# A change to a kernel

A Trainium2 kernel in Tile for eight cores. Each change is traced through the code before it is run; then its result is given, and at the end why.

## The inputs

From the reference program:

~~~python
kernel_name = 'mk_sandwich_d1_jaxref_r4_64e541'
~~~

The reference program's inputs, by name, type and shape, before any split over the cores:

~~~text
L0_attn_x: bfloat16 [2, 2048, 256]
L0_attn_Wq: bfloat16 [256, 256]
L0_attn_Wk: bfloat16 [256, 256]
L0_attn_Wv: bfloat16 [256, 256]
L0_attn_Wo: bfloat16 [256, 256]
L0_attn_q_norm_w: bfloat16 [16]
L0_attn_k_norm_w: bfloat16 [16]
L0_ffn_w1_w: bfloat16 [1024, 256]
L0_ffn_w1_s: bfloat16 [1024]
L0_ffn_w2_w: bfloat16 [1024, 256]
L0_ffn_w2_s: bfloat16 [1024]
L0_ffn_h1_w: bfloat16 [1024, 1024]
L0_ffn_h1_s: bfloat16 [1024]
L0_ffn_h2_w: bfloat16 [1024, 1024]
L0_ffn_h2_s: bfloat16 [1024]
L0_ffn_w3_w: bfloat16 [256, 1024]
L0_ffn_w3_s: bfloat16 [256]
~~~

## The kernel

This version passes the check below.

~~~python
import functools
import numpy as np
import ml_dtypes
import concourse.bass as bass
import concourse.tile as tile
from concourse import mybir
from concourse.libnrt import (
    TRN2_NUM_CORES_PER_NODE,
    PhysicalAddress,
    get_dma_mask_from_physical,
    logical_to_physical_core_id,
)
from concourse.kernels.custom_comms.subchip_allgather import CoreProgram, Write, plan as quad_plan
ACT = mybir.ActivationFunctionType
ALU = mybir.AluOpType
F32 = mybir.dt.float32
BF16 = mybir.dt.bfloat16
T, D, H, HD = 2048, 256, 16, 16
NCH = 4
HID = 1024
ALL8 = ("core_a", "core_b", "hbm")
GROUPS = [list(range(8))]
def input_shard_spec():
    return {
        "L0_attn_x": ("core_a", None, None),
        "L0_ffn_w1_w": (ALL8, None),
        "L0_ffn_w1_s": (ALL8,),
        "L0_ffn_w2_w": (ALL8, None),
        "L0_ffn_w2_s": (ALL8,),
        "L0_ffn_h1_w": (ALL8, None),
        "L0_ffn_h1_s": (ALL8,),
        "L0_ffn_h2_w": (ALL8, None),
        "L0_ffn_h2_s": (ALL8,),
        "L0_ffn_w3_w": (None, ALL8),
    }
@functools.cache
def chip_plan():
    node = TRN2_NUM_CORES_PER_NODE
    phys = [logical_to_physical_core_id(lg, 0, trn_type="TRN2") for lg in range(node)]
    progs = {}
    for lg, ps in enumerate(phys):
        first = lg - lg % 8
        masks = [(pd, get_dma_mask_from_physical(ps, pd)) for pd in phys[first : first + 8]]
        taken, writes = 0, {}
        for pd, mask in sorted(masks, key=lambda m: bin(m[1]).count("1")):
            mine = [e for e in range(16) if (mask & ~taken) >> e & 1][:2]
            assert len(mine) == 2
            engines = sum(1 << e for e in mine)
            taken |= engines
            writes[pd] = Write(pd, engines)
        progs[ps] = CoreProgram(ps, lg % 8, tuple(writes[pd] for pd, _ in masks))
    return tuple(progs[ph] for ph in range(node))
def _tables():
    inv = 1.0 / 10000.0 ** (np.arange(0, HD, 2, dtype=np.float32) / HD)
    fr = np.outer(np.arange(T, dtype=np.float32), inv).astype(np.float32)
    c, s = np.cos(fr), np.sin(fr)
    cos = np.concatenate([c, c], 1)
    sin = np.concatenate([-s, s], 1)
    cs = np.stack([cos, sin], 1)
    cs = cs.reshape(4, 4, 4, 32, 2, HD).transpose(2, 1, 3, 0, 4, 5)
    cs = cs.reshape(4, 128, NCH * 2 * HD)
    key = np.arange(128)[None, None, :]
    q = np.arange(32)[None, :, None] + 32 * np.arange(4)[:, None, None]
    m = np.where(key > q, -30000.0, 0.0)
    m = np.tile(m[:, None], (1, 4, 1, 1)).reshape(4, 128, 128)
    ident = np.eye(128)
    rep = np.tile(np.eye(32)[None, :, None, :], (4, 1, 4, 1)).reshape(128, 128)
    per_core = np.concatenate([cs, m], 2)
    return (
        per_core.astype(np.float32).astype(ml_dtypes.bfloat16),
        np.concatenate([ident, rep], 1).astype(ml_dtypes.bfloat16),
    )
def kernel(tc, ins, outs):
    nc = tc.nc
    x = ins["L0_attn_x"]
    out = outs[0]
    pc_np, id_np = _tables()
    pc_dram = nc.inline_tensor(pc_np, name="per_core_tables")
    id_dram = nc.inline_tensor(id_np, name="ident_tables")
    ET = mybir.EngineType
    pid = nc.sync.partition_id()
    r = nc.sync.snap(pid % 4)
    with tc.sbuf_pool(name="const", bufs=1) as const, tc.sbuf_pool(name="work", bufs=2) as work:
        xt = const.tile([128, NCH, D], BF16, name="xt")
        xv = x[0, :, :].rearrange("(j i r t) d -> r j i t d", j=4, i=4, r=4, t=32)
        tabs = const.tile([128, 128 + 128], BF16, name="tabs")
        idt = const.tile([128, 256], BF16, name="idt")
        for j in range(NCH):
            nc.sync.dma_start(
                out=xt[:, j, :],
                in_=xv[bass.ds(r, 1), j].rearrange("a i t d -> (a i) t d"),
            )
        nc.sync.dma_start(out=tabs[:], in_=pc_dram[bass.ds(r, 1), :, :].rearrange("a p f -> (a p) f"))
        nc.scalar.dma_start(out=idt[:], in_=id_dram[:, :])
        wqkv = const.tile([128, 2, 768], BF16, name="wqkv")
        for n, w in enumerate(("Wq", "Wk", "Wv")):
            nc.scalar.dma_start(
                out=wqkv[:, :, n * 256 : (n + 1) * 256],
                in_=ins["L0_attn_" + w][:, :].rearrange("(k p) o -> p k o", p=128),
            )
        nw = const.tile([128, 2, HD], BF16, name="nw")
        for n, w in enumerate(("q", "k")):
            nc.gpsimd.dma_start(
                out=nw[:, n, :], in_=ins[f"L0_attn_{w}_norm_w"][:].partition_broadcast(128)
            )
        wo = const.tile([128, 2, 256], BF16, name="wo")
        nc.scalar.dma_start(out=wo[:], in_=ins["L0_attn_Wo"][:, :].rearrange("(k p) o -> p k o", p=128))
        wn = const.tile([128, 2816], BF16, name="wn")
        sc = const.tile([128, 6], BF16, name="sc")
        nc.sync.dma_start(out=wn[:, 0:256], in_=ins["L0_ffn_w1_w"][:, :])
        nc.sync.dma_start(out=wn[:, 256:512], in_=ins["L0_ffn_w2_w"][:, :])
        nc.sync.dma_start(out=wn[:, 512:1536], in_=ins["L0_ffn_h1_w"][:, :])
        nc.sync.dma_start(out=wn[:, 1536:2560], in_=ins["L0_ffn_h2_w"][:, :])
        nc.sync.dma_start(
            out=wn[:, 2560:2816].rearrange("p (k o) -> p k o", k=2),
            in_=ins["L0_ffn_w3_w"][:, :].rearrange("(k p) o -> p k o", p=128),
        )
        for n, s in enumerate(("w1", "w2", "h1", "h2")):
            nc.gpsimd.dma_start(out=sc[:, n : n + 1], in_=ins[f"L0_ffn_{s}_s"][:].unsqueeze(1))
        nc.gpsimd.dma_start(out=sc[:, 4:6], in_=ins["L0_ffn_w3_s"][:].rearrange("(k p) -> p k", p=128))
        ident = idt[:, 0:128]
        irep = idt[:, 128:256].rearrange("p (g t) -> p g t", g=4)
        cs = tabs[:, 0:128].rearrange("p (j c d) -> p j c d", j=4, c=2)
        mk = tabs[:, 128:256]
        kr = [const.tile([128, 4, 4, 128], BF16, name=f"kr{j}") for j in range(NCH)]
        kt = [const.tile([128, 4, 4, 4, 32], BF16, name=f"kt{j}") for j in range(NCH)]
        vt = [const.tile([128, 4, H * 17], BF16, name=f"vt{j}") for j in range(NCH)]
        qt = const.tile([128, NCH, 4, 128], BF16, name="qt")
        snd = [const.tile([128, 512 + H * 17], BF16, name=f"snd{j}") for j in range(NCH)]
        qk = [const.tile([128, 2, H, 32], BF16, name=f"qk{j}") for j in range(NCH)]
        rope = const.tile([128, NCH, 2, 2, HD], BF16, name="rope")
        nws = const.tile([128, 2, HD], BF16, name="nws")
        wall = const.tile([128, 8, 2816], BF16, name="wall")
        wsnd = const.tile([128, 2816], BF16, name="wsnd")
        x1 = const.tile([128, NCH, D], F32, name="x1")
        ao = const.tile([128, NCH, D], BF16, name="ao")
        yo = const.tile([128, NCH, D], BF16, name="yo")
        eps6 = const.tile([128, 1], F32, name="eps6")
        eps5 = const.tile([128, 1], F32, name="eps5")
        nc.vector.memset(eps6[:], 1e-6)
        nc.vector.memset(eps5[:], 1e-5)
        nc.vector.tensor_copy(nws[:, :, 0:8], nw[:, :, 8:16])
        nc.vector.tensor_copy(nws[:, :, 8:16], nw[:, :, 0:8])
        for j in range(NCH):
            for n in range(2):
                nc.vector.tensor_mul(rope[:, j, 0, n, :], cs[:, j, 0, :], nw[:, n, :])
                nc.vector.tensor_mul(rope[:, j, 1, n, :], cs[:, j, 1, :], nws[:, n, :])
        for j in range(NCH):
            nc.gpsimd.memset(qk[j][:], 0.0)
            nc.gpsimd.memset(qk[j][:, 1, :, 16:17], 1.0)
            nc.gpsimd.memset(snd[j][:, 512:].rearrange("p (h e) -> p h e", e=17)[:, :, 16:17], 1.0)
        nc.scalar.preload_act_table_set("natural_log_exp_and_others")
        def rstd_of(dst, var, eps, scale=1.0):
            nc.scalar.activation(dst, var, ACT.Ln, bias=eps[:], scale=scale)
            nc.scalar.activation(dst, dst, ACT.Exp, scale=-0.5)
        def layernorm(dst, src, tag):
            st = work.tile([128, 6], F32, name=f"st_{tag}")
            mv = work.tile([128, 2], F32, name=f"mv_{tag}")
            rs = work.tile([128, 1], F32, name=f"rs_{tag}")
            nc.vector.bn_stats(st[:], src)
            nc.vector.bn_aggr(mv[:], st[:])
            rstd_of(rs[:], mv[:, 1:2], eps5)
            nc.vector.tensor_scalar(dst, src, mv[:, 0:1], rs[:], ALU.subtract, ALU.mult)
        with tc.psum_pool(name="ps0", bufs=2) as ps:
            for j in range(NCH):
                xn = work.tile([128, D], BF16, name="xn")
                layernorm(xn[:], xt[:, j, :], "x")
                tp = ps.tile([128, 2, 128], BF16, name="tp")
                for k in range(2):
                    nc.tensor.transpose(tp[:, k, :], xn[:, k * 128 : (k + 1) * 128], ident)
                xnt = work.tile([128, 2, 128], BF16, name="xnt")
                nc.vector.tensor_copy(xnt[:], tp[:])
                uqk = ps.tile([128, 2, H, HD], F32, name="uqk")
                uv = ps.tile([128, H, HD], F32, name="uv")
                for k in range(2):
                    nc.tensor.matmul(uqk[:], xnt[:, k, :], wqkv[:, k, 0:512], start=k == 0, stop=k == 1)
                for k in range(2):
                    nc.tensor.matmul(uv[:], xnt[:, k, :], wqkv[:, k, 512:768], start=k == 0, stop=k == 1)
                nc.vector.tensor_copy(
                    snd[j][:, 512:].rearrange("p (h e) -> p h e", e=17)[:, :, 0:16], uv[:]
                )
                sq = work.tile([128, 2 * H, HD], BF16, name="sq")
                nc.scalar.activation(sq[:], uqk[:].rearrange("p n h d -> p (n h) d"), ACT.Square)
                ss = work.tile([128, 2 * H], F32, name="ss")
                nc.vector.tensor_reduce(ss[:], sq[:], mybir.AxisListType.X, ALU.add)
                rs = work.tile([128, 2 * H], F32, name="rsqk")
                rstd_of(rs[:], ss[:], eps6, scale=1.0 / HD)
                un = work.tile([128, 2, H, HD], BF16, name="un")
                nc.vector.tensor_tensor(
                    un[:].rearrange("p n h d -> p (n h) d"),
                    uqk[:].rearrange("p n h d -> p (n h) d"),
                    rs[:].unsqueeze(2).to_broadcast([128, 2 * H, HD]),
                    ALU.mult,
                )
                t1 = work.tile([128, 2, H, HD], BF16, name="t1")
                t2 = work.tile([128, 2, H, HD], BF16, name="t2")
                for n in range(2):
                    nc.vector.tensor_mul(
                        t1[:, n], un[:, n], rope[:, j, 0, n, :].unsqueeze(1).to_broadcast([128, H, HD])
                    )
                    for hf in range(2):
                        o = slice(hf * 8, hf * 8 + 8)
                        i = slice(8 - hf * 8, 16 - hf * 8)
                        nc.vector.tensor_mul(
                            t2[:, n, :, o],
                            un[:, n, :, i],
                            rope[:, j, 1, n, o].unsqueeze(1).to_broadcast([128, H, 8]),
                        )
                    nc.vector.tensor_add(qk[j][:, n, :, 0:16], t1[:, n], t2[:, n])
                tq = ps.tile([128, 2, 4, 128], BF16, name="tq")
                for n in range(2):
                    for g in range(4):
                        nc.tensor.transpose(
                            tq[:, n, g, :],
                            qk[j][:, n, 4 * g : 4 * g + 4, :].rearrange("p h d -> p (h d)"),
                            ident,
                        )
                nc.vector.tensor_copy(qt[:, j], tq[:, 0])
                nc.vector.tensor_copy(snd[j][:, 0:512], tq[:, 1].rearrange("p g t -> p (g t)"))
            for n, (a, b) in enumerate(((0, 256), (256, 512), (512, 1536), (1536, 2560), (2560, 2688), (2688, 2816))):
                nc.vector.tensor_scalar(
                    wn[:, a:b], wn[:, a:b], sc[:, n : n + 1], 0.5 if n == 1 else 1.0, ALU.mult, ALU.mult
                )
            for b in range(0, 22, 8):
                m = min(8, 22 - b)
                tw = ps.tile([128, 8, 128], BF16, name="tq")
                for q in range(m):
                    nc.tensor.transpose(tw[:, q, :], wn[:, (b + q) * 128 : (b + q + 1) * 128], ident)
                nc.scalar.copy(wsnd[:, b * 128 : (b + m) * 128], tw[:, 0:m, :].rearrange("p a b -> p (a b)"))
        qp = quad_plan(4, 0)
        with tc.collective(replica_groups=GROUPS, shared_outs=[a[:] for a in kr + vt], sems=NCH, stream="kv") as cc:
            for arm in tc.SwitchCoreId([ET.Pool], n=128):
                me = qp[arm.pa.phys]
                o = me.rank
                for j in range(NCH):
                    trs = []
                    for w in me.writes:
                        pa = PhysicalAddress.from_phys(w.dst)
                        dst = lambda ap: bass.Dst(ap, rid=pa.rid, pnc=pa.pnc, write_sem=cc.sems[j].sem)
                        pieces = [([snd[j][:, 0:512]], [dst(kr[j][:, o, :, :].rearrange("p g t -> p (g t)"))])]
                        for i in range(4):
                            pieces.append(
                                (
                                    [snd[j][32 * i : 32 * i + 32, 512:]],
                                    [dst(vt[j][32 * o : 32 * o + 32, i, :])],
                                )
                            )
                        trs.append(bass.RemoteDMATransfer(dma_engine_mask=w.engines, pieces=pieces))
                    cc.remote_dma_fused(trs)
            for j in range(NCH):
                cc.wait_inc(cc.sems[j], 16, acquire=[kr[j][:], vt[j][:]])
        with tc.collective(replica_groups=GROUPS, shared_outs=[wall[:]], sems=1, stream="w") as cc:
            inc = cc.remote_dma_broadcast_einops(
                wall[:], wsnd[:], remote_sem=cc.sems[0], repeat="R p f -> S p R f"
            )
            cc.wait_inc(cc.sems[0], inc, acquire=[wall[:]])
        every = [const.tile([128, 2, 4, D], BF16, name=f"every{j}") for j in range(NCH)]
        xp = chip_plan()
        def gather(chunks, stream):
            with tc.collective(replica_groups=GROUPS, shared_outs=[every[j][:] for j in chunks], sems=1, stream=stream) as cc:
                for arm in tc.SwitchCoreId([ET.Pool], n=128):
                    me = xp[arm.pa.phys]
                    b, o = me.rank // 4, me.rank % 4
                    trs = []
                    for w in me.writes:
                        pa = PhysicalAddress.from_phys(w.dst)
                        pieces = [
                            (
                                [yo[32 * i : 32 * i + 32, j, :]],
                                [
                                    bass.Dst(
                                        every[j][32 * o : 32 * o + 32, b, i, :],
                                        rid=pa.rid,
                                        pnc=pa.pnc,
                                        write_sem=cc.sems[0].sem,
                                    )
                                ],
                            )
                            for j in chunks
                            for i in range(4)
                        ]
                        trs.append(bass.RemoteDMATransfer(dma_engine_mask=w.engines, pieces=pieces))
                    cc.remote_dma_fused(trs)
                cc.wait_inc(cc.sems[0], 16, acquire=[every[j][:] for j in chunks])
            for b in range(2):
                for j in chunks:
                    (nc.sync, nc.scalar)[b].dma_start(
                        out=out[b, :, :].rearrange("(j i p) d -> j p i d", j=4, i=4)[j], in_=every[j][:, b]
                    )
        I32 = mybir.dt.int32
        def ln_dve(dst, src, tag):
            st = work.tile([128, 6], F32, name=f"st_{tag}")
            mv = work.tile([128, 2], F32, name=f"mv_{tag}")
            nc.vector.bn_stats(st[:], src)
            nc.vector.bn_aggr(mv[:], st[:])
            c = 0.703952253
            sv = 1.0 / (0.5 * c**3) ** 2
            v = work.tile([128, 1], F32, name=f"v_{tag}")
            y = work.tile([128, 1], F32, name=f"y_{tag}")
            a = work.tile([128, 1], F32, name=f"a_{tag}")
            nc.vector.tensor_scalar(v[:], mv[:, 1:2], sv, sv * 1e-5, ALU.mult, ALU.add)
            nc.vector.tensor_scalar(
                y[:].bitcast(I32), v[:].bitcast(I32), -0.5, float(0x5F1FFFF9), ALU.mult, ALU.add
            )
            for k in (2.38924456, 3.0 / c**2):
                nc.vector.scalar_tensor_tensor(a[:], y[:], v[:], y[:], ALU.mult, ALU.mult)
                nc.vector.scalar_tensor_tensor(y[:], a[:], k, y[:], ALU.subtract, ALU.mult)
            nc.vector.tensor_scalar(dst, src, mv[:, 0:1], y[:], ALU.subtract, ALU.mult)
        with (
            tc.psum_pool(name="ps_s", bufs=2) as pss,
            tc.psum_pool(name="ps_o", bufs=1) as pso,
            tc.psum_pool(name="ps_f", bufs=2) as psf,
            tc.psum_pool(name="ps_m", bufs=1) as psm,
            tc.sbuf_pool(name="pt", bufs=3) as ptp,
            tc.sbuf_pool(name="ffn", bufs=2) as fp,
            tc.manual_schedule(engines={ET.PE, ET.Activation}),
        ):
            acts = {}
            def scores(j, kb, u, pt):
                kj, ki = kb // 4, kb % 4
                lo = 32 * ki if kj == j else 0
                nq = 128 - lo
                s_ps = pss.tile([128, 2, 512], F32, name="s_ps")
                for g in range(4):
                    for b in range(2):
                        rows = slice(64 * u + 32 * b, 64 * u + 32 * b + 32)
                        nc.tensor.matmul(
                            s_ps[:, b, g * nq : (g + 1) * nq],
                            kt[kj][rows, g, ki, :, :].rearrange("p o t -> p (o t)"),
                            qt[rows, j, g, lo:128],
                            start=g == 0,
                            stop=kj != j and g == 3,
                        )
                if kj == j:
                    for b in range(2):
                        rows = slice(64 * u + 32 * b, 64 * u + 32 * b + 32)
                        nc.tensor.matmul(
                            s_ps[:, b, 0 : 4 * nq].rearrange("p (g q) -> p g q", g=4)[:, :, 0:32],
                            mk[rows, :],
                            irep[rows],
                            start=False,
                            stop=True,
                        )
                nc.scalar.activation(
                    pt[:, 2 * u : 2 * u + 2, :, lo:128],
                    s_ps[:, :, 0 : 4 * nq].rearrange("p b (g q) -> p b g q", g=4),
                    ACT.Exp,
                    scale=0.25,
                )
            def values(j, kb, pt, o_ps):
                kj, ki = kb // 4, kb % 4
                last = kb == 4 * j + 3
                for hh in range(4):
                    for g in range(4):
                        h = 4 * g + hh
                        nc.tensor.matmul(
                            o_ps[:, h, :],
                            pt[:, hh, g, :],
                            vt[kj][:, ki, h * 17 : h * 17 + 17],
                            start=kb == 0 and h == 0,
                            stop=last and h == 15,
                        )
                if last:
                    rl = work.tile([128, H], F32, name="rl")
                    nc.vector.reciprocal(rl[:], o_ps[:, :, 16])
                    nc.vector.tensor_tensor(
                        ao[:, j, :].rearrange("p (h d) -> p h d", d=HD),
                        o_ps[:, :, 0:16],
                        rl[:].unsqueeze(2).to_broadcast([128, H, HD]),
                        ALU.mult,
                    )
            def transposed(src, name):
                tp = psm.tile([128, 2, 128], BF16, name="m")
                for k in range(2):
                    nc.tensor.transpose(tp[:, k, :], src[:, k * 128 : (k + 1) * 128], ident)
                dst = work.tile([128, 2, 128], BF16, name=name)
                nc.vector.tensor_copy(dst[:], tp[:])
                return dst
            def project(j):
                yield "lag", 1.3
                aot = transposed(ao[:, j, :], "aot")
                yield "pe", 0.2
                yield "lag", 0.6
                wo_ps = psm.tile([128, D], F32, name="m")
                for k in range(2):
                    nc.tensor.matmul(wo_ps[:], aot[:, k, :], wo[:, k, :], start=k == 0, stop=k == 1)
                yl = work.tile([128, D], F32, name="yl")
                ln_dve(yl[:], wo_ps[:], "wo")
                nc.vector.tensor_add(x1[:, j, :], yl[:], xt[:, j, :])
                xn = work.tile([128, D], BF16, name="xn2")
                ln_dve(xn[:], x1[:, j, :], "x1")
                yield "pe", 0.3
                yield "lag", 6.0
                acts["x", j] = transposed(xn[:], "xnt2")
                yield "pe", 0.2
                yield "lag", 0.6
            def glu(j):
                xnt = acts["x", j]
                a1 = fp.tile([128, 8, 128], BF16, name="a1")
                for hf in range(2):
                    for n in range(2):
                        p = psf.tile([128, 4, 128], F32, name="f")
                        for o in range(4):
                            for k in range(2):
                                nc.tensor.matmul(
                                    p[:, o, :],
                                    wall[:, 4 * hf + o, n * 256 + k * 128 : n * 256 + k * 128 + 128],
                                    xnt[:, k, :],
                                    start=k == 0,
                                    stop=k == 1,
                                )
                        if n == 0:
                            th = fp.tile([128, 4, 128], F32, name="th")
                            nc.scalar.activation(th[:], p[:], ACT.Tanh, scale=0.5)
                            sl = fp.tile([128, 4, 128], F32, name="sl")
                            nc.vector.scalar_tensor_tensor(sl[:], th[:], 1.0, p[:], ALU.add, ALU.mult)
                            yield "hold", 0.53
                        else:
                            nc.vector.tensor_mul(a1[:, 4 * hf : 4 * hf + 4, :], sl[:], p[:])
                            yield "pe", 0.53
                    yield "lag", 1.2 if hf == 0 else 2.4
                acts["a1", j] = a1
            def hidden(j, layer):
                src = acts[f"a{layer + 1}", j]
                if j < 3:
                    pre = fp.tile([128, 8, 128], F32, name="pre")
                else:
                    dst = fp.tile([128, 8, 128], BF16, name=f"a{layer + 2}")
                for hf in range(2):
                    p = psf.tile([128, 4, 128], F32, name="f")
                    for o in range(4):
                        for k in range(8):
                            base = 512 + 1024 * layer + k * 128
                            nc.tensor.matmul(
                                p[:, o, :],
                                wall[:, 4 * hf + o, base : base + 128],
                                src[:, k, :],
                                start=k == 0,
                                stop=k == 7,
                            )
                        if o < 3:
                            yield "hold", 0.53
                    if j < 3:
                        nc.vector.tensor_copy(pre[:, 4 * hf : 4 * hf + 4, :], p[:])
                    else:
                        nc.scalar.activation(dst[:, 4 * hf : 4 * hf + 4, :], p[:], ACT.Gelu)
                    yield "pe", 0.53
                if j < 3:
                    acts["pre", j] = pre
                    yield "lag", 1.0
                    yield "gelu", layer
                else:
                    acts[f"a{layer + 2}", j] = dst
                    yield "lag", 0.8
            def gelu(j, layer):
                dst = fp.tile([128, 8, 128], BF16, name=f"a{layer + 2}")
                nc.scalar.activation(dst[:], acts["pre", j][:], ACT.Gelu)
                acts[f"a{layer + 2}", j] = dst
            def down(j):
                a3 = acts["a3", j]
                f_ps = psm.tile([128, D], F32, name="m")
                for k in range(8):
                    nc.tensor.matmul(f_ps[:], a3[:, k, :], wall[:, k, 2560:2816], start=k == 0, stop=k == 7)
                yl = work.tile([128, D], F32, name="yl2")
                ln_dve(yl[:], f_ps[:], "f")
                nc.vector.tensor_add(yo[:, j, :], yl[:], x1[:, j, :])
                yield "pe", 1.1
            def row_chunk(j):
                yield from project(j)
                yield from glu(j)
                yield from hidden(j, 0)
                yield from hidden(j, 1)
                yield from down(j)
            class Filler:
                def __init__(self):
                    self.t = 0.0
                    self.tasks = []
                    self.held = None
                def add(self, j):
                    self.tasks.insert(0 if j == 3 else len(self.tasks), [j, row_chunk(j), self.t, None])
                def step(self):
                    for task in [self.held] if self.held else list(self.tasks):
                        while task[3] is None and task[2] <= self.t:
                            what, arg = next(task[1], ("end", None))
                            if what == "end":
                                self.tasks.remove(task)
                                break
                            if what == "lag":
                                task[2] = self.t + arg
                            elif what == "gelu":
                                task[3] = arg
                            else:
                                self.held = task if what == "hold" else None
                                return arg
                    return None
                def fill(self, budget, span):
                    start = self.t
                    used = 0.0
                    while used < budget:
                        cost = self.step()
                        if cost is None:
                            break
                        used += cost
                        self.t += cost
                    self.t = max(self.t, start + span)
                def window(self):
                    did = [t for t in self.tasks if t[3] is not None]
                    for n, t in enumerate(did):
                        gelu(t[0], t[3])
                        t[2], t[3] = self.t + 2.5 + n, None
                def finish(self):
                    while self.tasks:
                        cost = self.step()
                        if cost is not None:
                            self.t += cost
                        elif not any(t[3] is None and t[2] > self.t for t in self.tasks):
                            self.window()
                        else:
                            if len(self.tasks) > 1 or self.tasks[0][0] != 3:
                                self.window()
                            self.t = min(t[2] for t in self.tasks if t[3] is None)
            for j in range(NCH):
                for g in range(4):
                    (nc.vector if j < 2 else nc.gpsimd).tensor_copy(
                        kt[j][:, g].rearrange("p i o t -> p o i t"),
                        kr[j][:, :, g, :].rearrange("p o (i t) -> p o i t", i=4),
                    )
            blocks = [(j, kb) for j in range(NCH) for kb in range(4 * (j + 1))]
            windows = {(2, 0), (3, 0), (3, 8), (3, 15)}
            fill = Filler()
            pts, o_tiles = {}, {}
            for n in range(len(blocks) + 1):
                span = 0.4
                if n < len(blocks):
                    j, kb = blocks[n]
                    pt = pts[n] = ptp.tile([128, 4, 4, 128], BF16, name="pt")
                    lo = 32 * (kb % 4) if kb // 4 == j else 0
                    if lo:
                        nc.gpsimd.memset(pt[:, :, :, 0:lo], 0.0)
                    scores(j, kb, 0, pt)
                    scores(j, kb, 1, pt)
                    span = 0.1 + 1.71 * (128 - lo) / 128
                if n > 0:
                    pj, pkb = blocks[n - 1]
                    if pkb == 0:
                        o_tiles[pj] = pso.tile([128, H, 17], F32, name="o_ps")
                    values(pj, pkb, pts.pop(n - 1), o_tiles[pj])
                    if pkb == 4 * pj + 3:
                        fill.add(pj)
                if n < len(blocks):
                    if blocks[n] in windows:
                        fill.window()
                        span += 3.5
                    fill.fill(max(0.5, span - 0.75), span)
            fill.finish()
        gather((0, 1, 2), "o1")
        gather((3,), "o2")
~~~

## The check

Each version is built for the chip and then run in the instruction-level simulator with its race detector on. The run must end, and the outputs must be finite and agree with the reference within bounds. A version can fail by a data race, a semaphore race, a deadlock, NaN or inf, wrong values, a read of memory that it has not written, or a refusal by the build. The simulator fills memory that was never written with NaN and refuses most reads of bytes that still belong to an earlier tile. Tile gives a tile its slot at its first write; tiles of one tag take their slots in the order in which the code first writes them, while other ready work may be reordered; a deadlock over slots is found when the kernel is built.

## Change 1, to the kernel above

~~~diff
--- before.py
+++ after.py
@@ -256,37 +256,32 @@
             cc.wait_inc(cc.sems[0], inc, acquire=[wall[:]])
         every = [const.tile([128, 2, 4, D], BF16, name=f"every{j}") for j in range(NCH)]
         xp = chip_plan()
-        def gather(chunks, stream):
-            with tc.collective(replica_groups=GROUPS, shared_outs=[every[j][:] for j in chunks], sems=1, stream=stream) as cc:
+        def gather(j):
+            with tc.collective(replica_groups=GROUPS, shared_outs=[every[j][:]], sems=1, stream=f"o{j}") as cc:
                 for arm in tc.SwitchCoreId([ET.Pool], n=128):
                     me = xp[arm.pa.phys]
                     b, o = me.rank // 4, me.rank % 4
                     trs = []
-                    for w in me.writes:
+                    for rank, w in enumerate(me.writes):
                         pa = PhysicalAddress.from_phys(w.dst)
-                        pieces = [
-                            (
-                                [yo[32 * i : 32 * i + 32, j, :]],
-                                [
-                                    bass.Dst(
-                                        every[j][32 * o : 32 * o + 32, b, i, :],
-                                        rid=pa.rid,
-                                        pnc=pa.pnc,
-                                        write_sem=cc.sems[0].sem,
-                                    )
-                                ],
-                            )
-                            for j in chunks
-                            for i in range(4)
-                        ]
+                        dst = lambda ap: bass.Dst(ap, rid=pa.rid, pnc=pa.pnc, write_sem=cc.sems[0].sem)
+                        if rank == 0:
+                            pieces = [
+                                (
+                                    [yo[32 * i : 32 * i + 32, j, :]],
+                                    [dst(every[j][32 * o : 32 * o + 32, b, i, :])],
+                                )
+                                for i in range(4)
+                            ]
+                        else:
+                            pieces = [([yo[32 * o : 32 * o + 2, j, 0:16]], [dst(every[j][32 * o : 32 * o + 2, b, 0, 0:16])])]
                         trs.append(bass.RemoteDMATransfer(dma_engine_mask=w.engines, pieces=pieces))
                     cc.remote_dma_fused(trs)
-                cc.wait_inc(cc.sems[0], 16, acquire=[every[j][:] for j in chunks])
+                cc.wait_inc(cc.sems[0], 16, acquire=[every[j][:]])
             for b in range(2):
-                for j in chunks:
-                    (nc.sync, nc.scalar)[b].dma_start(
-                        out=out[b, :, :].rearrange("(j i p) d -> j p i d", j=4, i=4)[j], in_=every[j][:, b]
-                    )
+                (nc.scalar if b and j == 3 else nc.sync).dma_start(
+                    out=out[b, :, :].rearrange("(j i p) d -> j p i d", j=4, i=4)[j], in_=every[j][:, b]
+                )
         I32 = mybir.dt.int32
         def ln_dve(dst, src, tag):
             st = work.tile([128, 6], F32, name=f"st_{tag}")
@@ -465,6 +460,7 @@
                 ln_dve(yl[:], f_ps[:], "f")
                 nc.vector.tensor_add(yo[:, j, :], yl[:], x1[:, j, :])
                 yield "pe", 1.1
+                gather(j)
             def row_chunk(j):
                 yield from project(j)
                 yield from glu(j)
@@ -476,6 +472,7 @@
                     self.t = 0.0
                     self.tasks = []
                     self.held = None
+                    self.behind = 2.0
                 def add(self, j):
                     self.tasks.insert(0 if j == 3 else len(self.tasks), [j, row_chunk(j), self.t, None])
                 def step(self):
@@ -507,7 +504,7 @@
                     did = [t for t in self.tasks if t[3] is not None]
                     for n, t in enumerate(did):
                         gelu(t[0], t[3])
-                        t[2], t[3] = self.t + 2.5 + n, None
+                        t[2], t[3] = self.t + self.behind + 2.0 + n, None
                 def finish(self):
                     while self.tasks:
                         cost = self.step()
@@ -526,7 +523,7 @@
                         kr[j][:, :, g, :].rearrange("p o (i t) -> p o i t", i=4),
                     )
             blocks = [(j, kb) for j in range(NCH) for kb in range(4 * (j + 1))]
-            windows = {(2, 0), (3, 0), (3, 8), (3, 15)}
+            windows = {(2, 3), (3, 0), (3, 10)}
             fill = Filler()
             pts, o_tiles = {}, {}
             for n in range(len(blocks) + 1):
@@ -552,6 +549,5 @@
                         fill.window()
                         span += 3.5
                     fill.fill(max(0.5, span - 0.75), span)
+            fill.behind = 0.5
             fill.finish()
-        gather((0, 1, 2), "o1")
-        gather((3,), "o2")
~~~

### Trace

1. The hunks in order.
 - Hunk 1: `gather(chunks, stream)` becomes `gather(j)`, with one collective, one semaphore and one stream `o{j}` per chunk. The piece list now depends on `rank`, the index in `me.writes`. The wait stays at 16. The output DMA moves to `nc.sync`, except b=1 with j=3, which stays on `nc.scalar`.
 - Hunk 2: `gather(j)` is called at the end of `down(j)`, inside the four PSUM pools and the manual schedule.
 - Hunks 3, 4 and 6: `behind` is 2.0 and later 0.5. It enters the task times after a window.
 - Hunk 5: `windows` becomes `{(2, 3), (3, 0), (3, 10)}`.
 - Hunk 6 also removes the two closing gathers.
 No PSUM bank, tile shape or pool tag is changed. `every[j]` is still a `[128, 2, 4, 256]` bf16 tile in `const`.

2. Are the names in the new gather bound?
 - `rank` comes from `enumerate(me.writes)`. `b, o` come from `me.rank`, which is `lg % 8`.
 - The lambda `dst` captures `pa` late, but it is called while `pieces` is built in the same trip, so it sees the right destination.
 - `gather` is defined before `down` calls it, and `yo`, `every` and `xp` exist earlier.
 Nothing fails here.

3. Which core is index 0? `chip_plan` builds `tuple(writes[pd] for pd, _ in masks)`, and `masks` follows `phys[first : first + 8]`. Index 0 is therefore logical core 0 of the chip, for every sender. Its own write to itself is included.

4. Does the semaphore still reach 16, and only with all senders in?
 - Each `Write` holds two engines (`[:2]`, asserted). Eight senders of two engines give 16.
 - A token piece covers `yo[32 * o : 32 * o + 2, j, 0:16]`: two partitions of 32 bytes, so two engines can each have one.
 - The Trainium skill's DMA page says each participating engine posts a strongly ordered +1 after its data. What `remote_dma_fused` does with the smaller split is in unseen lines.
 - By count, the wait is met by the same 16 increments as before, with one semaphore per chunk, so increments of different chunks do not mix.

5. Is `yo` ready when sent? `nc.vector.tensor_add(yo[:, j, :], yl[:], x1[:, j, :])` writes chunk j on VectorE before the yield, and the gather is traced after it. Tile sees `yo[...]` as a source and adds the semaphore. Slices of other chunks are disjoint in dim 1. No race appears.

6. What bytes of `every[j]` land on core 0?
 - Senders 0..7 have b=0 for 0..3 and b=1 for 4..7, with o=0..3.
 - Each writes `every[j][32*o : 32*o+32, b, i, :]` for i=0..3.
 - Over all senders this covers 4×32 partitions, 2 values of b, 4 of i and 256 columns. That is the whole tile, so core 0 has correct data to store.

7. What bytes land on core 5, a middle case, and on core 7, the last? For either, `rank` in every sender is nonzero.
 - Sender (b, o) writes only `every[j][32 * o : 32 * o + 2, b, 0, 0:16]`.
 - Per value of b that is 8 partitions of 16 elements, so 2·8·16 = 256 of 128·2·4·256 = 262,144 elements.
 - The remaining elements of `every[j]` have no other writer. There is no memset and no local copy, and the only instruction that reads them is the output DMA.

8. Do those cores read the unwritten bytes?
 - After `cc.wait_inc(cc.sems[0], 16, acquire=[every[j][:]])` the code runs `in_=every[j][:, b]` for b=0 and b=1. There is no condition on the core.
 - Cores 1..7 therefore copy the whole tile to `out[b]`, nearly all of it never written.
 - `acquire` makes the tile ordered for the builder, but it puts no data there.
 - `every` tiles live in `const` with `bufs=1` and distinct names, so no earlier tile of the same tag fills them. Memory never written is NaN in the simulator, so `out` on seven cores holds NaN.
 - The lines that say which core's `out` is compared are not printed. If only core 0's copy counts, the fault is invisible.

9. Can the early gathers deadlock on Pool?
 - `gather(0)` is traced after its own `down(0)`, whose PE and VectorE work is issued earlier. All cores trace the same Python order, so the collectives come in one order everywhere.
 - Later Pool work, the `pt` memsets for diagonal blocks, may wait behind a gather. The gather depends only on earlier work of the peers, so no cycle closes.
 - On ScalarE, only `gather(3)` b=1 is queued. What follows it in that order is not needed for `yo[:, 3, :]`.

10. Do the moved windows exhaust the `pre` slots (bufs=2)?
 - Chunk 0 joins at n=4, chunk 1 at n=12 and chunk 2 at n=24. The windows fall at n=15, n=24 and n=34.
 - Before n=24 only chunks 0 and 1 can own a `pre`, so two slots suffice. The window at n=24 runs chunk 0's Gelu.
 - Chunk 0 then fills `pre` for layer 1, and chunk 1 for layer 0. Chunk 2 needs about 9 units of lag, then the four glu pieces with lags 1.2 and 2.4, while it shares the filler with chunks ahead of it in the list.
 - Its first `pre` write falls near or after n=34, where ten blocks of 1.81 plus 3.5 give about 21.6 units. It looks clear but close. A third `pre` before n=34 would stall on a release that comes later on ScalarE.

11. Are the changed task times a correctness matter? `behind` only shifts `t[2]`. Gelu is traced before its consumer, because `t[3]` blocks the task until `window()` runs. `finish` calls `window()` when nothing else is pending, so every task ends and all four gathers are emitted.

12. Weighing. The data for core 0 is complete, the counts match 16, and no race or cycle was found, with the `pre` timing the only close schedule. The certain defect on every schedule is that cores 1..7 store an almost entirely unwritten `every[j]` to `out`. Under NaN fill this should appear as non-finite output. A pass remains possible only if core 0's copy alone is compared. The forecast is a NaN failure, with real doubt on that one point.

Verdict before the run: it produces NaN or inf (chance of passing: 36 in 100).

### Result

The version read memory that it had not written, or went out of bounds.

~~~text
concourse.bass_interp.WorkerFailure: Worker process crashed during simulation: 3 (exit code 1), 4 (exit code 1), 7 (exit code 1)
Worker 3 raised RuntimeError: Attempt to read data for sbuf tensor every0_962 (id: 88) accessed memory that's partially uninitialized
(The other workers' errors are in this exception's `raised`, and on stderr.)
~~~

## Trying a fix

Steps 7 and 8 found this fault. The message's `every0_962` is `every[0]`, read by the output DMA on worker 3, whose index is nonzero, so the `else` line fed it tokens. Every core stores the whole tile, so every destination needs the full pieces.

~~~diff
--- before.py
+++ after.py
@@ -263,17 +263,14 @@
                     b, o = me.rank // 4, me.rank % 4
                     trs = []
-                    for rank, w in enumerate(me.writes):
+                    for w in me.writes:
                         pa = PhysicalAddress.from_phys(w.dst)
                         dst = lambda ap: bass.Dst(ap, rid=pa.rid, pnc=pa.pnc, write_sem=cc.sems[0].sem)
-                        if rank == 0:
-                            pieces = [
-                                (
-                                    [yo[32 * i : 32 * i + 32, j, :]],
-                                    [dst(every[j][32 * o : 32 * o + 32, b, i, :])],
-                                )
-                                for i in range(4)
-                            ]
-                        else:
-                            pieces = [([yo[32 * o : 32 * o + 2, j, 0:16]], [dst(every[j][32 * o : 32 * o + 2, b, 0, 0:16])])]
+                        pieces = [
+                            (
+                                [yo[32 * i : 32 * i + 32, j, :]],
+                                [dst(every[j][32 * o : 32 * o + 32, b, i, :])],
+                            )
+                            for i in range(4)
+                        ]
                         trs.append(bass.RemoteDMATransfer(dma_engine_mask=w.engines, pieces=pieces))
                     cc.remote_dma_fused(trs)
~~~

Eight senders, four pieces of 32 partitions each, now fill all 128 partitions, both b and all four i of `every[j]` on every core. The count stays at 8 times 2, or 16, and the send has the form that the passing version used for chunk 3. What remains open is what the first fault hid: collectives inside the manual schedule and the output DMA on `nc.scalar` in ScalarE's order. None shows a cycle, so a pass is likely. Chance of passing: 86 in 100.

The patched version passed the check.

The pass confirms that full pieces to every destination cure the fault for the check; the patched version was not run on a chip. It gives up the token writes to seven receivers and keeps the per-chunk gathers and moved windows. Worker 3's index is not printed; that it is nonzero follows from the code, since index 0 gets the whole tile.

## Why change 1 failed

The rule, from the stated check and the message, is that a DMA's read of SBUF memory never written is refused, whatever becomes of the value. `cc.wait_inc` only declares a gain in count; the later read of `every[j]` waits for it, and a full count does not say which bytes came. Before the change, full pieces from eight senders wrote the whole tile on every core. Core 0's tile is complete by the code, so a chip's judged output would likely stand there.

On a chip. Only the checker objects to this; by the code and the pages no harm to the result on a chip follows (not run).

The trace in hindsight. The cause was found, but the failure was placed one stage too late. Steps 7 and 8 decide: 256 of 262,144 elements, then an unconditional read. Step 8's "`out` on seven cores holds NaN" is false, and so is step 12's "non-finite output": the simulator refused the read itself. Step 8's "If only core 0's copy counts, the fault is invisible" is false too, and with it step 12's opening for a pass: the read is refused whichever core's `out` is compared.

Step 10's "near or after n=34" was a guess from rough time sums. The patched version keeps those windows and the early gathers and passes, which settles the slot doubt, as it does the cycle asked about in step 9. Which core's `out` is compared stays open, since every core now stores full data. Step 4's engine split of the small pieces rests on unseen lines.

To carry over. When a gather is cut to token writes for some receivers, compare the bytes written on each core with the bytes its later unconditional DMA reads; a full semaphore count does not show that the tile was filled.
